# A change to a kernel

A Trainium2 kernel in raw Bass. Each change is traced through the code before it is run; then its result is given, and at the end why.

## The inputs

From the reference program:

~~~python
kernel_name = 'mk_vit_tower_d4_tok_img768_r4_85742b'
~~~

The reference program's inputs, by name, type and shape:

~~~text
x: float32 [64, 64, 64, 3]
L0_tok_W: float32 [768, 192]
L0_tok_b: float32 [192]
L0_tok_pos_emb: float32 [16, 192]
L0_attn_delay_weights: int32 [1, 192]
L0_attn_membrane_potentials: float32 [1, 192]
L0_attn_decay_constant: float32 []
L0_attn_Wq: float32 [192, 192]
L0_attn_Wk: float32 [192, 192]
L0_attn_Wv: float32 [192, 192]
L0_attn_Wo: float32 [192, 192]
L0_attn_bo: float32 [192]
L0_ffn_router_w: float32 [8, 192]
L0_ffn_router_b: float32 [8]
L0_ffn_expert_w: float32 [8, 192, 192]
L0_ffn_expert_b: float32 [8, 192]
L1_attn_Wqkv: float32 [576, 192]
L1_attn_Wproj: float32 [192, 192]
L1_attn_bproj: float32 [192]
L1_attn_s_q: float32 []
L1_attn_s_k: float32 []
L1_attn_s_v: float32 []
L1_attn_s_attn: float32 []
L1_attn_s_after: float32 []
L1_ffn_attn_q: float32 [4, 192, 768]
L1_ffn_attn_k: float32 [4, 192, 768]
L1_ffn_attn_v: float32 [4, 192, 768]
L1_ffn_attn_o: float32 [4, 768, 192]
L1_ffn_ffn_wi: float32 [4, 192, 768]
L1_ffn_ffn_wo: float32 [4, 768, 192]
L1_ffn_ln1: float32 [4, 192]
L1_ffn_ln2: float32 [4, 192]
L1_ffn_ln_f: float32 [192]
L1_ffn_rel_emb: float32 [32, 12]
L1_ffn_gate_w: float32 [2, 192, 8]
L1_ffn_moe_w1: float32 [2, 8, 192, 768]
L1_ffn_moe_w2: float32 [2, 8, 768, 192]
L2_attn_Wq: float32 [192, 192]
L2_attn_bq: float32 [192]
L2_attn_Wk: float32 [192, 192]
L2_attn_bk: float32 [192]
L2_attn_Wv: float32 [192, 192]
L2_attn_bv: float32 [192]
L2_attn_Wo: float32 [192, 192]
L2_attn_bo: float32 [192]
L2_ffn_Wr: float32 [16, 192]
L2_ffn_W1: float32 [16, 192, 768]
L2_ffn_b1: float32 [16, 768]
L2_ffn_W2: float32 [16, 768, 192]
L2_ffn_b2: float32 [16, 192]
L3_attn_wq: float32 [192, 192]
L3_attn_bq: float32 [192]
L3_attn_wk: float32 [192, 192]
L3_attn_bk: float32 [192]
L3_attn_wv: float32 [192, 192]
L3_attn_bv: float32 [192]
L3_attn_wo: float32 [192, 192]
L3_attn_bo: float32 [192]
L3_ffn_router_w: float32 [16, 192]
L3_ffn_w1: float32 [192, 3072]
L3_ffn_w2: float32 [3072, 192]
~~~

## The kernel

This version passes the check below. Parts that the changes do not touch are left out, as marked.

~~~python
from contextlib import ExitStack
import concourse.bass as bass
from concourse import mybir
import numpy as np
ALU = mybir.AluOpType
ACT = mybir.ActivationFunctionType
F32 = mybir.dt.float32
BF16 = mybir.dt.bfloat16
I32 = mybir.dt.int32
U32 = mybir.dt.uint32
AX_X = mybir.AxisListType.X
P = 128
BATCH, SEQ, DIM = 64, 16, 192
TOK = BATCH * SEQ
NT = TOK // P
CH = 96
HALF = 512
REST = DIM - P
SPLIT = 768 + 384
PATCH_CHUNKS = 8
FF = 768
FC = FF // P
# ... lines 23 to 25 left out
ROUND = 1.5 * 2.0 ** 23
S_RING, PT_RING, O_RING, P_RING = 3, 2, 3, 3
QUAD = 32
QUADS = P // QUAD
X_SLOTS, W_SLOTS, O_SLOTS = 3, 4, 3
ROW = DIM + REST + 2
C_TOKEN, C_SECOND = DIM + REST, DIM + REST + 1
# ... lines 33 to 45 left out
def allocate(nc, ctx):
    k = Kern()
    k.nc = nc
    def sb(name, shape, dt=F32):
        return ctx.enter_context(nc.sbuf_tensor(name, shape, dt))
    def sem(name):
        return ctx.enter_context(nc.semaphore(name))
    k.bank = [ctx.enter_context(nc.psum_tensor(f"bank{i}", [P, HALF], F32)) for i in range(8)]
    k.h = sb("h", [P, NT, DIM])
    k.z = sb("z", [P, NT, DIM])
    k.rows = sb("rows", [P, NT, ROW])
    k.xn = k.rows[:, :, 0:DIM]
    k.blank = sb("blank", [P, ROW])
    k.xTs = sb("xT", [P, 2, TOK])
# ... lines 60 to 73 left out
    k.before = [sb(f"before{n}", [P, n_e, n_e]) for n, n_e in enumerate((8, 16, 16))]
# ... lines 75 to 83 left out
    k.wrs = sb("wr", [P, 2, 16])
# ... lines 85 to 91 left out
    k.iota = sb("iota", [P, NB_MAX])
    k.sel = sb("sel", [P, 2, NT, 16])
    k.selb = sb("selb", [P, NT * 16], BF16)
    k.base = sb("base", [P, NT, 16])
    k.picked = sb("picked", [P, 2, NT, 16])
    k.plan = sb("plan", [P, 4, 16])
    k.place = sb("place", [P, 2, NT])
    k.place_i = sb("place_i", [P, 2, NT], U32)
# ... lines 100 to 107 left out
    k.w1s = [sb("w1_0", [P, 2 * FF])]
# ... lines 109 to 146 left out
def issue_loads(sp, k, loads, earlier=0):
# ... lines 148 to 153 left out
    def link(ins, n=1):
        count[0] += 1
        ins.then_inc(sem, 1)
        eng.wait_ge(sem, count[0])
# ... lines 158 to 287 left out
def attention_phase(k, units, width, dim, units_per_bank, heads_in, score, masks, value, ctx_out, prep=None,
                    loads=()):
# ... lines 290 to 375 left out
def out_projection_phase(k, tiles, chunks, rows, ctx, w, dst, bias, loads=()):
    nc = k.nc
    per_bank = min(chunks, 3)
    nb = chunks // per_bank
# ... lines 380 to 430 left out
    sa, pr, ptb = k.sa, k.pr, k.ptb
# ... lines 432 to 543 left out
def narrow_heads_attention(k, qT, kx, vx, near, ctxT, wo, dst, rest, loads=()):
# ... lines 545 to 566 left out
    compact_attention_phase(k, score, near.unsqueeze(1).broadcast_to([P, HEADS, QUAD]), value, ctx_copies, project,
                            dst, rest, loads, spread=False)
def rope_projection_phase(k, w, biases, rope, qT, kT, kx, vx, loads=()):
# ... lines 570 to 730 left out
def router_phase(k, n_e, top, norm, before, has_bias, want_T, loads=(), sparse=False, split=False, part=None):
# ... lines 732 to 736 left out
    with nc.Block(no_gpsimd_drain=True) as block:
# ... lines 738 to 741 left out
        def _(pe):
# ... lines 743 to 747 left out
            if sparse:
                pe.wait_ge(k.chosen, 1)
# ... lines 750 to 752 left out
                mm.then_inc(k.counted, 1)
# ... lines 754 to 757 left out
                mm.then_inc(k.counted, 1)
# ... lines 759 to 765 left out
        def _(act):
            act.wait_ge(k.std_in, 1)
            act.activation(ex, ex, ACT.Exp).then_inc(k.std_out, 1)
# ... lines 769 to 783 left out
def choose_experts(k, dve, link, n_e, top, norm, before, part, count_bank, rank_bank, sparse=True):
# ... lines 785 to 792 left out
    earlier = before[:].unsqueeze(1).broadcast_to(full)
# ... lines 794 to 800 left out
    if sparse:
        dve.tensor_scalar(k.selb[:, 0:NT * n_e].rearrange("p (t e) -> p t e", e=n_e), cw, float(top), None,
                          ALU.is_lt).then_inc(k.chosen, 1)
# ... lines 804 to 818 left out
    if sparse:
        dve.wait_ge(k.normed, 1)
        for c in range(2):
            link(dve.tensor_tensor(k.picked[:, c, :, 0:n_e], k.sel[:, c, :, 0:n_e], cw, ALU.mult))
            link(dve.tensor_reduce(k.gate[:, c, :], k.picked[:, c, :, 0:n_e], AX_X, ALU.add))
def plan_blocks(k, dve, link, n_e, before, part, count_bank, rank_bank):
    nb = blocks_for(n_e)
    used, first, end = (k.plan[:, i, 0:n_e] for i in range(3))
    dve.wait_ge(k.counted, 1)
    link(dve.tensor_scalar(used, count_bank[:, 0:n_e], 1.0 / P, (P - 1.0) / (2 * P), ALU.mult, ALU.add))
    link(dve.tensor_scalar(used, used, ROUND, None, ALU.add))
    link(dve.tensor_scalar(used, used, -ROUND, None, ALU.add))
# ... lines 831 to 847 stand in the diff
                           k.iota[:, 0:nb].unsqueeze(2).broadcast_to([P, nb, n_e]), ALU.is_le))
    mine, last = k.owner[:, 1:nb + 1], k.owner[:, 0:nb]
    source = k.source_f[:, 0:nb]
    link(dve.tensor_reduce(mine, passed, AX_X, ALU.add))
    link(dve.tensor_scalar(mine, mine, float(n_e - 1), None, ALU.min))
    link(dve.tensor_tensor(k.same[:, 0:nb], mine, last, ALU.is_equal))
# ... lines 854 to 859 stand in the diff
                            bass.IndirectOffsetOnAxis(ap=k.source[:, b:b + 1], axis=0),
                            bounds_check=weights.shape[0] - 1, oob_is_err=False
                            ).then_inc(k.expert_loaded[i % W_SLOTS], 16)
def send_rows(pool, k):
    for c in range(2):
        for t in range(NT):
            pool.indirect_dma_start(k.rows_in, bass.IndirectOffsetOnAxis(ap=k.place_i[:, c, t:t + 1], axis=0),
                                    k.rows[:, t, :], None).then_inc(k.sent, 16)
    pool.wait_ge(k.sent, 16 * 2 * NT)
def expert_blocks_phase(k, n_e, func, dst, weights, use_b1=False, send=False, bias=False, scale=None,
                        started=False, loads=()):
    nc = k.nc
    nb = blocks_for(n_e)
    halves = [slice(o * REST, (o + 1) * REST) for o in range(2)]
# ... lines 874 to 877 left out
    with nc.Block(no_gpsimd_drain=True) as block:
        @block.sync
        def _(sp):
            if send:
                sp.wait_ge(k.owner_known, 1)
            for b in range(X_SLOTS if started else 0, nb):
# ... lines 884 to 887 left out
                if 0 <= b - X_SLOTS < len(loads):
                    sp.dma_start(*loads[b - X_SLOTS]).then_inc(k.loaded, 16)
            sp.wait_ge(k.loaded, 16 * len(loads))
# ... lines 891 to 899 left out
        def _(pool):
# ... lines 901 to 914 left out
            for s in range(W_SLOTS):
                pool.wait_ge(k.expert_loaded[s], 16 * fills(nb - 1 - (nb - 1 - s) % W_SLOTS, W_SLOTS))
# ... lines 917 to 920 left out
        def _(pe):
            def turn(b):
                if fills(b, X_SLOTS) > 0:
                    pe.wait_ge(k.x_loaded[b % X_SLOTS], 16 * fills(b, X_SLOTS))
                if b >= 2:
                    pe.wait_ge(k.rows_copied, b - 1)
                for c in range(2):
                    mm = pe.transpose(k.bank[b % 2][:, c * P:(c + 1) * P],
                                      k.xg[b % X_SLOTS][:, c * P:(c + 1) * P], k.ident[:])
                mm.then_inc(k.rows_turned, 1)
            def first(b):
                w = k.ew[b % W_SLOTS]
                pe.wait_ge(k.rows_copied, b + 1)
                if fills(b, W_SLOTS) > 0:
                    pe.wait_ge(k.expert_loaded[b % W_SLOTS], 16 * fills(b, W_SLOTS))
                if b >= 2:
                    pe.wait_ge(k.hid_step, b - 1)
                for m in range(FC):
                    pe.matmul(hidden(b, m % 2)[:, m // 2 * P:(m // 2 + 1) * P], w[:, m * P:(m + 1) * P],
                              k.xgT[b % 2][:, 0, :], start=(m < 2), stop=False)
                for m in range(FC):
                    half = halves[m % 2]
                    mm = pe.matmul(hidden(b, m % 2)[:, m // 2 * P:(m // 2 + 1) * P],
                                   w[half, FF + m // 2 * P:FF + (m // 2 + 1) * P], k.xgT[b % 2][half, 1, :],
                                   start=False, stop=(m >= FC - 2))
                    if m >= FC - 2:
                        mm.then_inc(k.l1_done, 1)
            def second(b):
                w = k.ew[b % W_SLOTS]
                pe.wait_ge(k.hid_step, b + 1)
# ... lines 951 to 972 left out
        def _(act):
            for b in range(nb):
# ... lines 975 to 977 left out
                if use_b1:
                    for m in range(FC):
                        ins = act.activation(k.hg[b % 2][:, m, :], hidden(b, m % 2)[:, m // 2 * P:(m // 2 + 1) * P], func,
                                             bias=k.ew[b % W_SLOTS][:, EXPERT + m:EXPERT + m + 1])
                else:
                    for o in range(2):
                        ins = act.activation(k.hg[b % 2][:, o:FC:2, :],
# ... lines 985 to 1025 left out
def linear_experts_phase(k, w, n_e, loads=()):
    pairs = n_e // 2
# ... lines 1028 to 1064 left out
def hidden_phase(k, n_e, func, dst, expert, groups=((0, 1, 2, 3, 4, 5),), weighted=True, use_b1=False, loads=()):
# ... lines 1066 to 1068 left out
    units = 2 * slots
    n_g = len(groups)
    per_bank = min(n_g, 2)
    banks = 4 * (n_g // per_bank)
# ... lines 1073 to 1075 left out
    def first(pe, r, u):
        s, n = u // 2, u % 2
        if n == 0:
            pe.wait_ge(k.w_loaded[s], 16 + 16 * n_loads * r)
        for m in range(FC):
            g = (r * units + u) * FC + m
            pe.wait_ge(k.hid_step, g + 1)
            for c in range(2):
                mm = pe.matmul(k.bank[(u * FC + m) % 4][:], k.w1[s][:, c, m * P:(m + 1) * P],
                               k.xT[:, c, n * HALF:(n + 1) * HALF], start=(c == 0), stop=(c == 1))
            mm.then_inc(k.l1_done, 1)
    def second(pe, r, u):
# ... lines 1088 to 1100 left out
    with nc.Block(no_gpsimd_drain=True) as block:
# ... lines 1102 to 1129 left out
        def _(act):
            act.sem_inc(k.hid_step, 4)
            def body(r):
                for u in range(units):
                    act.wait_ge(k.acc_step, (r * units + u + 1) * unit_steps)
                    for m in range(FC):
# ... lines 1136 to 1139 left out
                        else:
                            ins = act.activation(k.hT[u % 2][:, m, :], src, func)
# ... lines 1142 to 1148 left out
        def _(dve):
            dve.sem_inc(k.acc_step, start)
            def body(r):
                for u in range(units):
                    for t in range(4):
                        tile = 4 * (u % 2) + t
                        for b in range(n_g // per_bank):
                            i = t * (n_g // per_bank) + b
                            dve.wait_ge(k.l2_done, (r * units + u) * banks + i + 1)
                            for j in range(per_bank):
# ... lines 1159 to 1162 left out
                                if weighted:
                                    col = (slots * r + u // 2) * n_g + b * per_bank + j
                                    ins = dve.scalar_tensor_tensor(out, src, k.cw[:, tile, bass.ds(col, 1)], out,
                                                                   ALU.mult, ALU.add)
                                else:
                                    ins = dve.tensor_tensor(out, src, out, ALU.add)
# ... lines 1169 to 1175 left out
def quant_projection_phase(k, w, qi, ki, qx, vx, loads=()):
    jobs = [(which, m, n) for which in range(2) for m in range(2) for n in range(2)]
    total = len(jobs) + NT // 2
    def place(i):
# ... lines 1180 to 1183 left out
    with k.nc.Block(no_gpsimd_drain=True) as block:
# ... lines 1185 to 1206 left out
        def _(dve):
            link = chain(dve, k.dve_step)
            link(dve.reciprocal(k.rscal[:], k.scal[:, 0:6]))
            for i in range(total):
                bank, rows, cols, col, _ = place(i)
# ... lines 1212 to 1221 left out
        def _(pool):
            pool.memset(vx[:], 0.0).then_inc(k.cleared, 1)
            pool.wait_ge(k.cleared, 1)
            for i in range(total):
                _, rows, cols, _, dst = place(i)
                pool.wait_ge(k.quant_a, i + 1)
                if dst is not None:
                    ins = pool.tensor_scalar(dst, k.tmp[i % 2][0:rows, 1, 0:cols], -ROUND, None, ALU.add)
                else:
                    for j in range(2):
# ... lines 1232 to 1234 left out
                        ins = pool.tensor_scalar(out, src, -ROUND, None, ALU.add)
# ... lines 1236 to 1245 left out
def quant_attention_phase(k, ki, qx, vx, near, wo, dst, rest):
# ... lines 1247 to 1259 left out
    with nc.Block(no_gpsimd_drain=True) as block:
# ... lines 1261 to 1297 left out
        def _(act):
            act.wait_ge(k.half_sum, 1)
            for t in range(NT):
# ... lines 1301 to 1309 left out
                for j in range(2):
                    ins = act.activation(attb[t % 2][quadrant(j), :, quadrant(j)], k.xr[t % 2][quadrant(j)], ACT.Identity,
# ... lines 1312 to 1314 left out
        def _(dve):
# ... lines 1316 to 1324 left out
            for s in range(NT + 2):
                t = s
                if t < NT:
                    x = k.xr[t % 2]
                    dve.wait_ge(k.exp_done, t + 1)
# ... lines 1330 to 1340 left out
                    if t >= 2:
                        dve.wait_ge(k.pv_done, t - 1)
                    for j in range(2, QUADS):
                        ins = dve.tensor_scalar(attb[t % 2][quadrant(j), :, quadrant(j)], x[quadrant(j)], -ROUND, None,
                                                ALU.add)
                    ins.then_inc(k.spread, 1)
                t = s - 1
                if 0 <= t < NT:
                    o = k.octx[t % 2]
                    dve.wait_ge(k.pv_done, t + 1)
                    if t >= 2:
                        dve.wait_ge(k.ctx_copied, t - 1)
# ... lines 1353 to 1355 left out
                if t >= 0:
                    dve.wait_ge(k.projected, t + 1)
                    dve.wait_ge(k.residual, t + 1)
                    dve.tensor_tensor(dst[:, t, :], p_bank(t), dst[:, t, :], ALU.add).then_inc(k.added, 1)
        @block.gpsimd
        def _(pool):
# ... lines 1362 to 1364 left out
            for t in range(NT):
# ... lines 1366 to 1370 left out
                if t >= 2:
                    pool.wait_ge(k.projected, t - 1)
                pool.tensor_scalar(k.ctxT[t % 2][:].rearrange("p c q -> p (c q)"), o[:], -ROUND,
                                   k.scal[:, C_SAFTER:C_SAFTER + 1], ALU.add, ALU.mult).then_inc(k.ctx_copied, 1)
    end_phase(k)
def t5_bias_phase(k, bias16):
    with k.nc.Block(no_gpsimd_drain=True) as block:
        @block.vector
        def _(dve):
            for half in range(2):
                cols = slice(half * SEQ, (half + 1) * SEQ)
# ... lines 1382 to 1384 left out
def t5_pair_phase(k, a_layer, b_layer, buf, z, loads):
    nc = k.nc
    units = 2 * NT
    pairs = [(k.bank[2 * i], k.bank[2 * i + 1]) for i in range(3)]
    score_bank, turn_bank = k.bank[6], k.bank[7]
    halves = [slice(o * REST, (o + 1) * REST) for o in range(2)]
    eps = 1e-6
    def layer(u):
        return (a_layer, b_layer)[u // NT]
    def tile(u):
        return z[:, u % NT, :]
    def turned_second(u):
        return buf.xb[u % 2][:] if u < NT else k.xTs[:, :, (u - NT) * P:(u - NT + 1) * P]
# ... lines 1398 to 1401 left out
    with nc.Block(no_gpsimd_drain=True) as block:
# ... lines 1403 to 1406 left out
        def _(pe):
            def features(pair, w, x):
                for m in range(FC):
                    pe.matmul(pair[m % 2][:, even(m)], w[:, m * P:(m + 1) * P], x[:, 0, :], start=(m < 2), stop=False)
                for m in range(FC):
                    half = halves[m % 2]
                    mm = pe.matmul(pair[m % 2][:, even(m)], w[half, FF + m // 2 * P:FF + (m // 2 + 1) * P],
                                   x[half, 1, :], start=False, stop=(m >= FC - 2))
                return mm
            def turn(u):
# ... lines 1417 to 1437 stand in the diff
                                  start=True, stop=False)
                    for o in range(2):
# ... lines 1440 to 1445 stand in the diff
                    if w >= 1:
                        pe.wait_ge(k.ffn_out, w)
                    for m in range(FC):
                        for j in range(QUADS):
                            rows = slice(j * QUAD, (j + 1) * QUAD)
                            mm = pe.matmul(score_bank[rows, m * 2 * QUAD:(m + 1) * 2 * QUAD], buf.qT[u % 2][:, m, rows],
                                           buf.kx[u % 2][:, m, :, rows], start=True, stop=True)
                    mm.then_inc(k.scores, 1)
                if 0 <= w < NT:
                    pe.wait_ge(k.second_kept, w + 1)
                    features(pairs[0], layer(w).wi, buf.xb[w % 2]).then_inc(k.l1_done, 1)
                if 0 <= a < units:
                    pe.wait_ge(k.spread, a + 1)
                    pe.wait_ge(k.v_kept_a, min(s + 1, units))
                    pe.wait_ge(k.v_kept_v, min(s + 1, units))
                    banks = pairs[1] + pairs[2]
                    for m in range(FC):
                        for o in range(2):
                            for j in range(QUADS):
                                rows = slice(j * QUAD, (j + 1) * QUAD)
                                mm = pe.matmul(banks[j][64 * o:64 * o + 64, m * QUAD:(m + 1) * QUAD],
# ... lines 1467 to 1479 stand in the diff
                    else:
                        pe.wait_ge(k.ffn_out, w)
                    if w < NT:
                        pe.wait_ge(k.relu_a, w + 1)
                        pe.wait_ge(k.relu_v, w + 1)
                        for m in range(FC):
                            mm = pe.matmul(score_bank[:, 0:DIM], buf.hT[w % 2][:, m, :], layer(w).wo2[:, m, :],
# ... lines 1487 to 1505 stand in the diff
                return act.activation(buf.junk[:, which, u % 2, :], tile(u), ACT.Square, accum_out=buf.ssq[:, which, u:u + 1])
            def keep_turned(dst, weights):
                for c in range(2):
                    ins = act.activation(dst[:, c, :], turn_bank[:, c * P:(c + 1) * P], ACT.Copy, scale=weights[:, c:c + 1])
                return ins
            for u in range(2):
# ... lines 1512 to 1517 stand in the diff
                    act.wait_ge(k.q_made, u + 1)
                    if u >= 2:
                        act.wait_ge(k.scores, u - 1)
# ... lines 1521 to 1582 stand in the diff
                    dve.wait_ge(k.projected, w + 1)
                    dve.tensor_tensor(tile(w), turn_bank[:, 0:DIM], tile(w), ALU.add).then_inc(k.added, 1)
                    norm(w, 1, k.scaled_second, k.normed_second)
                if u < units:
                    dve.wait_ge(k.k_made, u + 1)
                    if u >= 2:
                        dve.wait_ge(k.scores, u - 1)
                    else:
                        dve.wait_ge(k.cleared, 2 * u + 2)
# ... lines 1592 to 1599 stand in the diff
                        dve.wait_ge(k.pv_done, u - 1)
                    dve.tensor_copy(buf.v[u % 2][:, FF // 2:FF], pairs[2][1][:, 0:FF // 2]).then_inc(k.v_kept_v, 1)
                    dve.wait_ge(k.scores, u + 1)
                    if u >= 2:
                        dve.wait_ge(k.exp_done, u - 1)
                    sa = buf.sa[u % 2]
                    dve.tensor_tensor(sa[:], score_bank[:, 0:HEADS * QUAD].rearrange("p (h q) -> p h q", q=QUAD),
                                      k.t5_bias[:], ALU.add).then_inc(k.biased, 1)
                    dve.wait_ge(k.biased, u + 1)
                    dve.tensor_reduce(buf.nmax[:, u % 2, :], sa[:], AX_X, ALU.max).then_inc(k.max_done, 1)
                if 0 <= w < NT:
                    dve.wait_ge(k.l1_done, w + 1)
                    if w >= 2:
                        dve.wait_ge(k.l2_done, w - 1)
                    dve.tensor_scalar(buf.hT[w % 2][:, 1:FC:2, :], three(pairs[0][1]), 0.0, None,
                                      ALU.max).then_inc(k.relu_v, 1)
                if u < units:
                    pr = buf.pr[u % 2]
                    dve.wait_ge(k.exp_done, u + 1)
                    dve.tensor_reduce(buf.rsum[:, u % 2, :], pr[:], AX_X, ALU.add).then_inc(k.summed, 1)
# ... lines 1620 to 1622 left out
                    if u >= 2:
                        dve.wait_ge(k.pv_done, u - 1)
                    dve.transpose(buf.ptb[u % 2][:], pr[:]).then_inc(k.spread, 1)
                if w >= 0:
                    dve.wait_ge(k.l2_done, w + 1)
                    if w < NT:
                        ins = dve.tensor_tensor(tile(w), score_bank[:, 0:DIM], tile(w), ALU.add)
                    else:
                        ins = dve.tensor_copy(k.logits[:, w - NT, 0:8], score_bank[:, 0:8])
                    ins.then_inc(k.ffn_out, 1)
        @block.gpsimd
        def _(pool):
            per_head = [P, HEADS, QUAD]
            link = chain(pool, k.pool_step)
            def double(u, which, squared, scaled, doubled):
                root = buf.rstd[:, which, u:u + 1]
                pool.wait_ge(squared, u + 1)
                link(pool.tensor_scalar(root, buf.ssq[:, which, u:u + 1], 1.0 / DIM, eps, ALU.mult, ALU.add))
                pool.tensor_tensor(root, root, buf.power[:], ALU.pow).then_inc(scaled, 1)
                pool.wait_ge(scaled, u + 1)
# ... lines 1643 to 1650 stand in the diff
                    pool.wait_ge(k.cleared, 2 * i + o + 1)
            for s in range(units + 2):
# ... lines 1653 to 1660 stand in the diff
                    pool.tensor_tensor(sa[:], sa[:], buf.nmax[:, u % 2, :].unsqueeze(2).broadcast_to(per_head),
                                       ALU.subtract).then_inc(k.shifted, 1)
                    pool.wait_ge(k.inverted, u + 1)
                    pool.tensor_tensor(pr[:], pr[:], buf.rinv[:, u % 2, :].unsqueeze(2).broadcast_to(per_head),
                                       ALU.mult).then_inc(k.normalised, 1)
    end_phase(k)
def t5_choice_phase(k, part, weights, loads):
    nc = k.nc
    n_e, nb = 8, blocks_for(8)
    halves = [slice(o * REST, (o + 1) * REST) for o in range(2)]
    with nc.Block(no_gpsimd_drain=True) as block:
        @block.sync
        def _(sp):
            for dst, src in loads:
                sp.dma_start(dst, src).then_inc(k.loaded, 16)
# ... lines 1676 to 1680 left out
                sp.wait_ge(k.x_loaded[i], 16)
            sp.wait_ge(k.loaded, 16 * len(loads))
# ... lines 1683 to 1711 stand in the diff
                    i = 4 * n + t
                    if i >= 4:
                        pe.wait_ge(k.acc_step, i - 3)
                    for m in range(FC):
# ... lines 1716 to 1722 stand in the diff
                               start=(t == 0), stop=(t == NT - 1))
            mm.then_inc(k.counted, 1)
            width = NT * n_e
            for s in range(NT):
# ... lines 1727 to 1734 stand in the diff
        def _(act):
            act.wait_ge(k.std_in, 1)
            act.activation(k.ex[:, :, 0:n_e], k.ex[:, :, 0:n_e], ACT.Exp).then_inc(k.std_out, 1)
            for n in range(2):
                for m in range(FC):
                    i = n * FC + m
                    act.wait_ge(k.l1_done, i + 1)
                    act.activation(k.hT[n][:, m, :], k.bank[i % 4][:], ACT.Relu).then_inc(k.hid_step, 1)
# ... lines 1743 to 1750 left out
def build(nc, a, out, stop=99):
    with ExitStack() as ctx:
# ... lines 1753 to 1760 left out
        def tensor(stack, name, shape, dt=F32):
            return stack.enter_context(nc.sbuf_tensor(name, shape, dt))
# ... lines 1763 to 1775 left out
        def expert_slots(w1, w2, b1, base=0):
# ... lines 1777 to 1836 left out
        with stage() as st:
# ... lines 1838 to 1841 left out
            wo = tensor(st, "l1_wo", [P, 2, DIM])
# ... lines 1843 to 1854 left out
            quant_attention_phase(k, ki, qx, vx, near01[:], wo, k.h, k.bias)
        if stop <= 3:
            return store(k, out)
        with stage() as st:
            k.t5_bias = tensor(st, "t5_bias", [P, HEADS, QUAD])
            bias16 = tensor(st, "bias16", [P, HEADS, SEQ])
            one, two = Kern(), Kern()
            one.qkv = k.wA[:, 0:3 * SPLIT].rearrange("p (w n) -> p w n", w=3)
            two.qkv = tensor(st, "t5_qkv", [P, 3, SPLIT])
            one.wi, two.wi = tensor(st, "t5_wi", [P, SPLIT]), k.w1s[0][:, 0:SPLIT]
            one.wo2, two.wo2 = tensor(st, "t5_wo2", [P, FC, DIM]), k.w2[0]
            one.wo, two.wo = (tensor(st, f"t5_wo{i}", [P, FC, DIM]) for i in range(2))
# ... lines 1867 to 1878 stand in the diff
            with nc.Fori(0, 2) as r:
                with stage() as sub:
# ... lines 1881 to 1883 left out
                    buf.xa, buf.xb = ring("xa", [P, 2, P]), ring("xb", [P, 2, P])
                    buf.qT, buf.kx, buf.v = ring("qT", [P, FC, P]), ring("kx", [P, FC, 2, P]), ring("v", [P, FF])
                    buf.sa, buf.pr, buf.ptb = (ring(name, [P, HEADS, QUAD]) for name in ("sa", "pr", "ptb"))
                    buf.ctx, buf.hT = ring("ctx", [P, FC, P]), ring("hT", [P, FC, P])
                    buf.power = tensor(sub, "t5_power", [P, 1])
                    buf.junk = tensor(sub, "t5_junk", [P, 2, 2, DIM])
                    buf.ssq, buf.rstd = (tensor(sub, f"t5_{name}", [P, 2, 2 * NT]) for name in ("ssq", "rstd"))
# ... lines 1891 to 1897 stand in the diff
                    k.hT = [tensor(sub, f"t5_hidden{i}", [P, FC, HALF]) for i in range(2)]
                    k.rank_a = tensor(sub, "t5_ra", [P, NT * 64])
# ... lines 1900 to 1907 left out
        for level in (2, 3):
            with stage() as st:
# ... lines 1910 to 1913 left out
                wo = tensor(st, f"l{level}_wo", [CH, 2, DIM])
# ... lines 1915 to 1986 left out
    return np.repeat(v, P, axis=0)
def columns(v):
    return np.asarray(v).reshape(2, CH).T
def lay_out(i):
# ... lines 1991 to 2025 left out
    for n_e in (8, 16):
        nb = blocks_for(n_e)
# ... lines 2028 to 2046 left out
    q = np.arange(SEQ)
    rel = q[None, :] - q[:, None]
    dist = np.abs(rel)
# ... lines 2050 to 2056 stand in the diff
    a["t5_wi"] = np.stack([split_columns(i["L1_ffn_ffn_wi"][l], P) for l in layers])
    a["t5_wo2"] = np.stack([hidden_major(i["L1_ffn_ffn_wo"][l]) for l in layers])
    a["t5_ln1"] = np.stack([twice(i["L1_ffn_ln1"][l]) for l in layers])
    a["t5_ln2s"] = np.stack([twice(i["L1_ffn_ln2"][l]) for l in layers])
    a["t5_lnf"] = rows(i["L1_ffn_ln_f"])
    a["t5_gate"] = np.stack([split_rows(i["L1_ffn_gate_w"][m]) for m in range(2)])
    a["t5_moe"] = np.concatenate([np.concatenate([split_columns(w1, P), hidden_major(w2).reshape(P, -1)], axis=1)
                                  for w1, w2 in zip(i["L1_ffn_moe_w1"].reshape(16, DIM, FF),
                                                    i["L1_ffn_moe_w2"].reshape(16, FF, DIM))])
# ... lines 2066 to 2078 left out
    cols = []
# ... lines 2080 to 2098 left out
~~~

## The check

Each version is built for the chip and then run in the instruction-level simulator with its race detector on. The run must end, and the outputs must be finite and agree with the reference within bounds. A version can fail by a data race, a semaphore race, a deadlock, NaN or inf, wrong values, a read of memory that it has not written, or a refusal by the build. The simulator fills memory that was never written with NaN and refuses most reads of bytes that still belong to an earlier tile.

## Change 1, to the kernel above

~~~diff
--- before.py
+++ after.py
@@ -831,17 +831,6 @@
     square = k.rank_a[:, 0:n_e * n_e].rearrange("p (e f) -> p e f", f=n_e)
     link(dve.tensor_tensor(square, used.unsqueeze(1).broadcast_to([P, n_e, n_e]), before[:], ALU.mult))
     link(dve.tensor_reduce(first, square, AX_X, ALU.add))
-    dve.wait_ge(k.counted, 2)
-    base = k.base[:, :, 0:n_e]
-    link(dve.scalar_tensor_tensor(base, first.unsqueeze(1).broadcast_to([P, NT, n_e]), float(P),
-                                  rank_bank[:, 0:NT * n_e].rearrange("p (t e) -> p t e", e=n_e), ALU.mult, ALU.add))
-    for c in range(2):
-        link(dve.tensor_tensor(k.picked[:, c, :, 0:n_e], k.sel[:, c, :, 0:n_e], base, ALU.mult))
-        link(dve.tensor_reduce(k.place[:, c, :], k.picked[:, c, :, 0:n_e], AX_X, ALU.add))
-    link(dve.tensor_tensor(k.picked[:, 0, :, 0:n_e], k.sel[:, 1, :, 0:n_e],
-                           k.iota[:, 0:n_e].unsqueeze(1).broadcast_to([P, NT, n_e]), ALU.mult))
-    link(dve.tensor_reduce(k.rows[:, :, C_SECOND], k.picked[:, 0, :, 0:n_e], AX_X, ALU.add))
-    dve.tensor_copy(k.place_i[:], k.place[:]).then_inc(k.chosen, 1)
     link(dve.tensor_tensor(end, first, used, ALU.add))
     passed = k.rank_b[:, 0:nb * n_e].rearrange("p (b e) -> p b e", e=n_e)
     link(dve.tensor_tensor(passed, end.unsqueeze(1).broadcast_to([P, nb, n_e]),
@@ -854,6 +843,17 @@
     link(dve.tensor_scalar(source, mine, float(P), part, ALU.mult, ALU.add))
     link(dve.tensor_tensor(k.same[:, 0:nb], k.same[:, 0:nb], k.cont[0 if n_e == 8 else 1][:], ALU.mult))
     dve.tensor_tensor(k.source[:, 0:nb], source, k.same[:, 0:nb], ALU.add).then_inc(k.chosen, 1)
+    dve.wait_ge(k.counted, 2)
+    base = k.base[:, :, 0:n_e]
+    link(dve.scalar_tensor_tensor(base, first.unsqueeze(1).broadcast_to([P, NT, n_e]), float(P),
+                                  rank_bank[:, 0:NT * n_e].rearrange("p (t e) -> p t e", e=n_e), ALU.mult, ALU.add))
+    for c in range(2):
+        link(dve.tensor_tensor(k.picked[:, c, :, 0:n_e], k.sel[:, c, :, 0:n_e], base, ALU.mult))
+        link(dve.tensor_reduce(k.place[:, c, :], k.picked[:, c, :, 0:n_e], AX_X, ALU.add))
+    link(dve.tensor_tensor(k.picked[:, 0, :, 0:n_e], k.sel[:, 1, :, 0:n_e],
+                           k.iota[:, 0:n_e].unsqueeze(1).broadcast_to([P, NT, n_e]), ALU.mult))
+    link(dve.tensor_reduce(k.rows[:, :, C_SECOND], k.picked[:, 0, :, 0:n_e], AX_X, ALU.add))
+    dve.tensor_copy(k.place_i[:], k.place[:]).then_inc(k.chosen, 1)
 def fetch_expert(pool, k, i, nb, weights):
     b = sorted_block(i, nb)
     pool.indirect_dma_start(k.ew[i % W_SLOTS][:, 0:weights.shape[1]], None, weights,
@@ -1417,21 +1417,27 @@
                 pe.transpose(turn_bank[:, 0:P], k.rows[:, u % NT, 0:P], k.ident[:])
                 return pe.transpose(turn_bank[:, P:2 * P], k.rows[:, u % NT, P:C_TOKEN], k.ident[:])
             for s in range(-1, units + 2):
-                u, a, w = s, s - 1, s - 2
+                u, a, w, n = s, s - 1, s - 2, s + 1
                 if 0 <= u < units:
                     qkv, x = layer(u).qkv, buf.xa[u % 2]
+                    if u == NT:
+                        pe.wait_ge(k.loaded, 16 * len(loads))
                     pe.wait_ge(k.first_kept, u + 1)
-                    if w >= 1 and w - 1 < NT:
-                        pe.wait_ge(k.relu_a, w)
-                        pe.wait_ge(k.relu_v, w)
                     features(pairs[0], qkv[:, 0, :], x).then_inc(k.q_made, 1)
-                    if u >= 2:
-                        pe.wait_ge(k.ctx_copied, u - 1)
+                if 0 <= w < units:
+                    pe.wait_ge(k.ctx_copied, w + 1)
+                    for m in range(FC):
+                        mm = pe.matmul(turn_bank[:, 0:DIM], buf.ctx[w % 2][:, m, :], layer(w).wo[:, m, :],
+                                       start=(m == 0), stop=(m == FC - 1))
+                    mm.then_inc(k.projected, 1)
+                if 0 <= u < units:
                     features(pairs[1], qkv[:, 1, :], x).then_inc(k.k_made, 1)
-                if 0 <= w < units:
-                    pe.wait_ge(k.normed_second, w + 1)
-                    pe.wait_ge(k.doubled_second, w + 1)
-                    turn(w).then_inc(k.turned_second, 1)
+                if n < units:
+                    pe.wait_ge(k.normed_first, n + 1)
+                    pe.wait_ge(k.doubled_first, n + 1)
+                    if w >= 0:
+                        pe.wait_ge(k.added, w + 1)
+                    turn(n).then_inc(k.turned_first, 1)
                 if 0 <= u < units:
                     for o in range(2):
                         pe.matmul(pairs[2][o][:, 0:FF // 2], x[:, 0, :], qkv[:, 2, o * FF // 2:(o + 1) * FF // 2],
@@ -1440,6 +1446,13 @@
                         mm = pe.matmul(pairs[2][o][:, 0:FF // 2], x[halves[o], 1, :], qkv[halves[o], 2, FF:SPLIT],
                                        start=False, stop=True)
                     mm.then_inc(k.v_made, 1)
+                if 0 <= w < units:
+                    pe.wait_ge(k.normed_second, w + 1)
+                    pe.wait_ge(k.doubled_second, w + 1)
+                    if n < units:
+                        pe.wait_ge(k.first_kept, n + 1)
+                    turn(w).then_inc(k.turned_second, 1)
+                if 0 <= u < units:
                     pe.wait_ge(k.q_kept, u + 1)
                     pe.wait_ge(k.k_kept_a, u + 1)
                     pe.wait_ge(k.k_kept_v, u + 1)
@@ -1467,13 +1480,6 @@
                                                buf.v[a % 2][rows, (2 * m + o) * 64:(2 * m + o + 1) * 64],
                                                buf.ptb[a % 2][rows, 2 * m + o, :], start=True, stop=True)
                     mm.then_inc(k.pv_done, 1)
-                n = s + 1
-                if n < units:
-                    pe.wait_ge(k.normed_first, n + 1)
-                    pe.wait_ge(k.doubled_first, n + 1)
-                    if w >= 0:
-                        pe.wait_ge(k.second_kept, w + 1)
-                    turn(n).then_inc(k.turned_first, 1)
                 if 0 <= w < units:
                     if u < units:
                         pe.wait_ge(k.biased, u + 1)
@@ -1487,19 +1493,10 @@
                                            start=(m == 0), stop=(m == FC - 1))
                     else:
                         pe.wait_ge(k.second_kept, w + 1)
-                        if w == NT:
-                            pe.wait_ge(k.loaded, 16 * len(loads))
-                        x = turned_second(w)
-                        pe.matmul(score_bank[:, 0:8], x[:, 0, :], k.wrs[:, 0, 0:8], start=True, stop=False)
-                        mm = pe.matmul(score_bank[:, 0:8], x[0:REST, 1, :], k.wrs[0:REST, 1, 0:8], start=False, stop=True)
+                        x2 = turned_second(w)
+                        pe.matmul(score_bank[:, 0:8], x2[:, 0, :], k.wrs[:, 0, 0:8], start=True, stop=False)
+                        mm = pe.matmul(score_bank[:, 0:8], x2[0:REST, 1, :], k.wrs[0:REST, 1, 0:8], start=False, stop=True)
                     mm.then_inc(k.l2_done, 1)
-                if 0 <= a < units:
-                    pe.wait_ge(k.ctx_copied, a + 1)
-                    pe.wait_ge(k.first_kept, min(s + 2, units))
-                    for m in range(FC):
-                        mm = pe.matmul(turn_bank[:, 0:DIM], buf.ctx[a % 2][:, m, :], layer(a).wo[:, m, :],
-                                       start=(m == 0), stop=(m == FC - 1))
-                    mm.then_inc(k.projected, 1)
         @block.scalar
         def _(act):
             def square(u, which):
@@ -1512,6 +1509,15 @@
                 square(u, 0).then_inc(k.squared_first, 1)
             act.wait_ge(k.turned_first, 1)
             keep_turned(buf.xa[0], layer(0).ln1).then_inc(k.first_kept, 1)
+            def keep_context(a):
+                act.wait_ge(k.pv_done, a + 1)
+                if a >= 2:
+                    act.wait_ge(k.projected, a - 1)
+                banks = pairs[1] + pairs[2]
+                for j in range(QUADS):
+                    ins = act.activation(buf.ctx[a % 2][:, :, j * QUAD:(j + 1) * QUAD],
+                                         banks[j][:, 0:FC * QUAD].rearrange("p (m q) -> p m q", q=QUAD), ACT.Copy)
+                ins.then_inc(k.ctx_copied, 1)
             for s in range(units + 2):
                 u, a, w, n = s, s - 1, s - 2, s + 1
                 if u < units:
@@ -1521,62 +1527,59 @@
                     for o in range(2):
                         ins = act.activation(buf.qT[u % 2][:, o:FC:2, :], three(pairs[0][o]), ACT.Copy)
                     ins.then_inc(k.q_kept, 1)
+                if 0 <= w < units:
+                    act.wait_ge(k.added, w + 1)
+                    square(w, 1).then_inc(k.squared_second, 1)
+                if u < units:
                     act.wait_ge(k.k_made, u + 1)
                     if u < 2:
                         act.wait_ge(k.cleared, 2 * u + 2)
                     for o in range(2):
                         ins = act.activation(buf.kx[u % 2][halves[o], 0:FC:2, o, :], three(pairs[1][0])[halves[o]], ACT.Copy)
                     ins.then_inc(k.k_kept_a, 1)
-                if 0 <= w < units:
-                    act.wait_ge(k.turned_second, w + 1)
-                    if 2 <= w < NT:
-                        act.wait_ge(k.l1_done, w - 1)
-                    if w == NT:
+                if n < units:
+                    act.wait_ge(k.turned_first, n + 1)
+                    if n >= 2:
+                        act.wait_ge(k.v_made, n - 1)
+                    if n == NT:
                         act.wait_ge(k.loaded, 16 * len(loads))
-                    keep_turned(turned_second(w), layer(w).ln2).then_inc(k.second_kept, 1)
+                    keep_turned(buf.xa[n % 2], layer(n).ln1).then_inc(k.first_kept, 1)
+                if n + 1 < units:
+                    if n + 1 >= NT:
+                        act.wait_ge(k.ffn_out, n + 2 - NT)
+                    square(n + 1, 0).then_inc(k.squared_first, 1)
                 if u < units:
                     act.wait_ge(k.v_made, u + 1)
                     if u >= 2:
                         act.wait_ge(k.pv_done, u - 1)
                     act.activation(buf.v[u % 2][:, 0:FF // 2], pairs[2][0][:, 0:FF // 2], ACT.Copy).then_inc(k.v_kept_a, 1)
+                if 0 <= w < units:
+                    act.wait_ge(k.turned_second, w + 1)
+                    if 2 <= w < NT:
+                        act.wait_ge(k.l1_done, w - 1)
+                    keep_turned(turned_second(w), layer(w).ln2).then_inc(k.second_kept, 1)
+                if w >= NT and a < units:
+                    keep_context(a)
+                if u < units:
+                    act.wait_ge(k.shifted, u + 1)
+                    if u >= 2:
+                        act.wait_ge(k.spread, u - 1)
+                    act.activation(buf.pr[u % 2][:], buf.sa[u % 2][:], ACT.Exp).then_inc(k.exp_done, 1)
                 if 0 <= w < NT:
                     act.wait_ge(k.l1_done, w + 1)
                     if w >= 2:
                         act.wait_ge(k.l2_done, w - 1)
                     act.activation(buf.hT[w % 2][:, 0:FC:2, :], three(pairs[0][0]), ACT.Relu).then_inc(k.relu_a, 1)
-                if u < units:
-                    act.wait_ge(k.shifted, u + 1)
-                    if u >= 2:
-                        act.wait_ge(k.spread, u - 1)
-                    act.activation(buf.pr[u % 2][:], buf.sa[u % 2][:], ACT.Exp).then_inc(k.exp_done, 1)
-                if 0 <= a < units:
-                    act.wait_ge(k.pv_done, a + 1)
-                    if a >= 2:
-                        act.wait_ge(k.projected, a - 1)
-                    banks = pairs[1] + pairs[2]
-                    for j in range(QUADS):
-                        ins = act.activation(buf.ctx[a % 2][:, :, j * QUAD:(j + 1) * QUAD],
-                                             banks[j][:, 0:FC * QUAD].rearrange("p (m q) -> p m q", q=QUAD), ACT.Copy)
-                    ins.then_inc(k.ctx_copied, 1)
-                if n < units:
-                    act.wait_ge(k.turned_first, n + 1)
-                    if n >= 2:
-                        act.wait_ge(k.v_made, n - 1)
-                    keep_turned(buf.xa[n % 2], layer(n).ln1).then_inc(k.first_kept, 1)
-                if n + 1 < units:
-                    if n + 1 >= NT:
-                        act.wait_ge(k.ffn_out, n + 2 - NT)
-                    square(n + 1, 0).then_inc(k.squared_first, 1)
-                if 0 <= a < units:
-                    act.wait_ge(k.added, a + 1)
-                    square(a, 1).then_inc(k.squared_second, 1)
+                if w < NT and a >= 0:
+                    keep_context(a)
         @block.vector
         def _(dve):
             def norm(u, which, scaled, normed):
                 dve.wait_ge(scaled, u + 1)
                 dve.tensor_scalar(k.xn[:, u % NT, :], tile(u), buf.rstd[:, which, u:u + 1], None,
                                   ALU.mult).then_inc(normed, 1)
-            norm(0, 0, k.scaled_first, k.normed_first)
+            for u in range(2):
+                norm(u, 0, k.scaled_first, k.normed_first)
             for s in range(units + 2):
                 u, w = s, s - 2
                 if w >= 0:
@@ -1592,8 +1595,8 @@
                     for o in range(2):
                         ins = dve.tensor_copy(buf.kx[u % 2][halves[o], 1:FC:2, o, :], three(pairs[1][1])[halves[o]])
                     ins.then_inc(k.k_kept_v, 1)
-                if s + 1 < units:
-                    norm(s + 1, 0, k.scaled_first, k.normed_first)
+                if s + 2 < units:
+                    norm(s + 2, 0, k.scaled_first, k.normed_first)
                 if u < units:
                     dve.wait_ge(k.v_made, u + 1)
                     if u >= 2:
@@ -1643,8 +1646,9 @@
                 pool.tensor_scalar(k.rows[:, u % NT, DIM:C_TOKEN], z[:, u % NT, P:DIM], root, None,
                                    ALU.mult).then_inc(doubled, 1)
             link(pool.memset(buf.power[:], -0.5))
-            double(0, 0, k.squared_first, k.scaled_first, k.doubled_first)
-            pool.wait_ge(k.doubled_first, 1)
+            for u in range(2):
+                double(u, 0, k.squared_first, k.scaled_first, k.doubled_first)
+            pool.wait_ge(k.doubled_first, 2)
             for i in range(2):
                 for o in range(2):
                     pool.memset(buf.kx[i][halves[1 - o], :, o, :], 0.0).then_inc(k.cleared, 1)
@@ -1653,8 +1657,8 @@
                 u, w = s, s - 2
                 if w >= 0:
                     double(w, 1, k.squared_second, k.scaled_second, k.doubled_second)
-                if s + 1 < units:
-                    double(s + 1, 0, k.squared_first, k.scaled_first, k.doubled_first)
+                if s + 2 < units:
+                    double(s + 2, 0, k.squared_first, k.scaled_first, k.doubled_first)
                 if u < units:
                     sa, pr = buf.sa[u % 2], buf.pr[u % 2]
                     pool.wait_ge(k.max_done, u + 1)
@@ -1683,29 +1687,28 @@
         @block.gpsimd
         def _(pool):
             pool.wait_ge(k.chosen, 2)
+            for i in range(W_SLOTS):
+                fetch_expert(pool, k, i, nb, weights)
+            pool.wait_ge(k.chosen, 3)
             send_rows(pool, k)
             pool.sem_inc(k.owner_known, 1)
-            pool.wait_ge(k.chosen, 3)
-            for i in range(W_SLOTS):
-                fetch_expert(pool, k, i, nb, weights)
             for i in range(W_SLOTS):
                 pool.wait_ge(k.expert_loaded[i], 16)
             pool.dma_reset(k.sem_range)
         @block.tensor
         def _(pe):
-            def first(n):
+            def first(n, m):
                 cols = slice(n * HALF, (n + 1) * HALF)
-                for m in range(0, FC, 2):
-                    i = n * FC + m
-                    if i >= 4:
-                        pe.wait_ge(k.hid_step, i - 2)
-                    banks = [k.bank[(i + o) % 4][:] for o in range(2)]
-                    for o in range(2):
-                        pe.matmul(banks[o], k.w1s[0][:, (m + o) * P:(m + o + 1) * P], k.xTs[:, 0, cols],
-                                  start=True, stop=False)
-                    for o in range(2):
-                        pe.matmul(banks[o], k.w1s[0][halves[o], FF + m // 2 * P:FF + (m // 2 + 1) * P],
-                                  k.xTs[halves[o], 1, cols], start=False, stop=True).then_inc(k.l1_done, 1)
+                i = n * FC + m
+                if i >= 4:
+                    pe.wait_ge(k.hid_step, i - 2)
+                banks = [k.bank[(i + o) % 4][:] for o in range(2)]
+                for o in range(2):
+                    pe.matmul(banks[o], k.w1s[0][:, (m + o) * P:(m + o + 1) * P], k.xTs[:, 0, cols],
+                              start=True, stop=False)
+                for o in range(2):
+                    pe.matmul(banks[o], k.w1s[0][halves[o], FF + m // 2 * P:FF + (m // 2 + 1) * P],
+                              k.xTs[halves[o], 1, cols], start=False, stop=True).then_inc(k.l1_done, 1)
             def second(n):
                 pe.wait_ge(k.hid_step, (n + 1) * FC)
                 for t in range(4):
@@ -1716,7 +1719,7 @@
                         mm = pe.matmul(k.bank[4 + t][:, 0:DIM], k.hT[n][:, m, t * P:(t + 1) * P], k.w2[0][:, m, :],
                                        start=(m == 0), stop=(m == FC - 1))
                     mm.then_inc(k.l2_done, 1)
-            first(0)
+            first(0, 0)
             pe.wait_ge(k.chosen, 1)
             for t in range(NT):
                 mm = pe.matmul(k.bank[4][:, 0:n_e], k.onesb[:], k.selb[:, t * n_e:(t + 1) * n_e],
@@ -1727,8 +1730,9 @@
                 mm = pe.matmul(k.bank[5][:, s * n_e:width], (k.onesb if s else k.tri)[:],
                                k.selb[:, 0:width - s * n_e], start=(s == 0), stop=(s == NT - 1))
             mm.then_inc(k.counted, 1)
-            first(1)
-            pe.wait_ge(k.chosen, 2)
+            for i in range(2, 2 * FC, 2):
+                first(i // FC, i % FC)
+            pe.wait_ge(k.chosen, 3)
             second(0)
             second(1)
         @block.scalar
@@ -1867,12 +1871,9 @@
             one.ln1, two.ln1 = (tensor(st, f"t5_ln1{i}", [P, 2]) for i in range(2))
             one.ln2, two.ln2 = tensor(st, "t5_ln2", [P, 2]), k.ln2s
             def pair_loads(first):
-                second = first + 1
                 return ([(one.qkv[:, i, :], a["t5_wqkv"][first, :, i, :]) for i in range(3)]
-                        + [(one.wo[:], a["t5_wo"][first]), (one.wi[:], a["t5_wi"][first]), (one.wo2[:], a["t5_wo2"][first])]
-                        + [(two.qkv[:, i, :], a["t5_wqkv"][second, :, i, :]) for i in range(3)]
-                        + [(two.wo[:], a["t5_wo"][second]), (one.ln1[:], a["t5_ln1"][first]),
-                           (two.ln1[:], a["t5_ln1"][second]), (one.ln2[:], a["t5_ln2s"][first])])
+                        + [(one.wo[:], a["t5_wo"][first]), (one.wi[:], a["t5_wi"][first]), (one.wo2[:], a["t5_wo2"][first]),
+                           (one.ln1[:], a["t5_ln1"][first]), (one.ln2[:], a["t5_ln2s"][first])])
             norm_phase(k, k.h, 1e-5, loads=pair_loads(0) + [(bias16[:], a["t5_bias16"]), (k.bias[:], a["t5_lnf"])])
             t5_bias_phase(k, bias16)
             t5_start_phase(k)
@@ -1891,7 +1892,8 @@
                     buf.nmax, buf.rsum, buf.rinv = (tensor(sub, f"t5_{name}", [P, 2, HEADS])
                                                     for name in ("nmax", "rsum", "rinv"))
                     t5_pair_phase(k, one, two, buf, k.z,
-                                  loads=[(two.wi, a["t5_wi"][2 * r + 1]), (two.wo2[:], a["t5_wo2"][2 * r + 1]),
+                                  loads=[(two.qkv[:], a["t5_wqkv"][2 * r + 1]), (two.wo[:], a["t5_wo"][2 * r + 1]),
+                                         (two.ln1[:], a["t5_ln1"][2 * r + 1]), (two.wi, a["t5_wi"][2 * r + 1]), (two.wo2[:], a["t5_wo2"][2 * r + 1]),
                                          (two.ln2[:], a["t5_ln2s"][2 * r + 1]), (k.wrs[:, :, 0:8], a["t5_gate"][r]),
                                          clear_rows(blocks_for(8))])
                 with stage() as sub:
@@ -2050,7 +2052,7 @@
     large = 8 + (np.log(np.maximum(dist, 1).astype(np.float32) / 8) / np.log(16) * 8).astype(np.int32)
     bucket = (rel > 0) * 16 + np.where(dist < 8, dist, np.minimum(large, 15))
     a["t5_bias16"] = np.concatenate([i["L1_ffn_rel_emb"][bucket].transpose(0, 2, 1)] * (P // SEQ), axis=0)
-    layers = (0, 1, 2, 3, 3, 3)
+    layers = (0, 1, 2, 3, 3)
     a["t5_wqkv"] = np.stack([np.stack([split_columns(i[f"L1_ffn_attn_{c}"][l], by) for c, by in (("q", P), ("k", P), ("v", FF // 2))],
                                         axis=1) for l in layers])
     a["t5_wo"] = np.stack([hidden_major(i["L1_ffn_attn_o"][l]) for l in layers])
~~~

### Trace

1. Inventory in diff order.
 - `plan_blocks`: the base/place/`place_i` group moves behind the `source` write. The second increment of `chosen` now follows `k.source`, the third `k.place_i`.
 - PE of `t5_pair_phase`: the relu waits before q features go. The projection moves from slot a+1 to slot w+2. `turn(n)` and `turn(w)` move, and turn_bank gets new waits. PE waits on `loaded` at u == NT.
 - Act: `keep_context`, new order of square, first_kept, second_kept and Exp.
 - DVE and Pool: first norm two units ahead, prologue of two.
 - `t5_choice_phase`: Pool fetches at chosen 2, sends at 3. `first(n, m)` is split. PE waits chosen 3.
 - `pair_loads` loses two.qkv, two.wo and two.ln1, which move to the pair phase loads. `layers` has 5 entries.

2. `plan_blocks`. `first` is linked before both groups. `end`, `passed` and `source` never read `base`, `picked` or `place`. `k.rows[:, :, C_SECOND]` is linked before the `place_i` copy, so increment 3 covers `place_i` and the row column. The later gate code rewrites `k.picked`, whose last read is a linked reduce. The `source` add is not linked, but the instructions after it do not touch its output. Closed.

3. pairs[0]. Does q of unit u overwrite hidden sums of w-1 that are still being read? In slot s-1 PE ran `pe.wait_ge(k.relu_a, w + 1)` and the relu_v twin with that slot's w, giving counts s-2 now. Slot 5: unit 2's hidden was waited for in slot 4 with count 3. Once w-1 >= NT there is no wi product, and the q_kept wait before scores covers the bank. Closed.

4. pairs[1] and pairs[2]. Slot s-1 wrote PV of unit s-2 there. Slot s now waits `ctx_copied, w + 1` = s-1 before k features, the same number as the removed `u - 1`. At s=2 it is 1. At s=16 PV(15) follows ctx_copied 15. At s=0 and 1 no context exists. PV(a) also follows k_kept and v_kept. Closed.

5. turn_bank in a middle slot, s=5: projection(3), `turn(6)`, `turn(3)`.
 - Before projection(3), the last use is turn(2) second in slot 4, read by Act; slot 4's `second_kept, w + 1` is 3. Covered.
 - turn(6) waits added 4, so the DVE read is over.
 - turn(3) waits first_kept 7.
 - First slots: turn(0) in s=-1; first_kept 1 before turn(1); first_kept 2 before turn(2); first_kept 3 in slot 2 before projection(0).
 - Last slots, s=15 to 17: n >= 16, so only normed_second and doubled_second stand between projection and `turn(w)`. normed_second needs scaled_second, squared_second and then added, which is the DVE read of the bank. For w >= NT the logits branch waits second_kept before the next projection. Closed.

6. SBUF rings. `xa[n % 2]` is rewritten after v_made n-1, which is unit n-2: slot 5 writes xa[0] for 6 after v_made 5, unit 4. `ctx[a % 2]` waits projected a-1, unit a-2. Act's split is `w < NT and a >= 0` for s=1..9, a=0..8, and `w >= NT and a < units` for s=10..16, a=9..15; all 16 once. xb still waits l1_done w-1.

7. Rows and z. First norm s+2 uses row (s+2)%8, second norm row (s-2)%8: four apart. The earlier reader of row (s+2)%8 is turn of w=s-6, ordered through the chain that Act's turned waits begin. Layer two: unit 8 is squared in slot 6 after `ffn_out, n + 2 - NT` = 1, which is unit 0, finished in slot 2. Unit 15 is squared in slot 13 after ffn_out 8, unit 7 from slot 9. Right tile values.

8. Deadlock, slot s. Act square(w,1) needs added: DVE needs projected: PE needs ctx_copied s-1 from Act's slot s-1. That context needs pv_done of the same earlier slot, which PE issues before its relu waits. turn(n) needs normed_first and doubled_first s+2, issued in slot s-1 or the prologue (slot 0 needs 2, and the prologue gives 2). Act square(n+1) precedes DVE norm(s+2). Act's new `keep_context` before Exp in s >= 10 needs PV(a), which needs spread from slot s-1 and v_kept s+1, issued earlier by Act and DVE. Exp then needs shifted: DVE reaches max_done from scores without the context. In s <= 9 Exp comes before relu_a; its shifted value does not depend on relu. DVE gives max_done before waiting on l1. No cycle.

9. Load readiness. PE waits loaded before qkv of unit 8. Its two.wo use (slot 10) and wrs use come later. Act waits at n == NT before ln1 of unit 8, so ln2s in slot 10 follows too. `two.qkv[:]` is [P,3,SPLIT] like `t5_wqkv[2r+1]`. The indices are 1 and 3. If the omitted next-pair call passes 2r+2, it reaches 4, the last of five entries. `qkv` and `x` for the split v block stay bound from the same slot; `x2` avoids a rename clash.

10. Choice phase. `range(2, 12, 2)` gives (0,2),(0,4),(1,0),(1,2),(1,4), with (0,0) before. At i=4 hid_step 2 frees banks 0,1; at i=10 hid_step 8 frees banks 2,3. l1_done still totals 12. PE reaches counts before waiting on hidden steps. `second` writes banks 4 and 5 only after chosen 3, which follows `base`'s read of rank_bank; count 2 would no longer have been enough. Pool fetches after `source` and sends after `place_i` and C_SECOND; owner_known comes after sent. Where the `k.ew` slots lie is in lines left out; the printed lines show no overlap with the counting buffers.

11. Other users of `plan_blocks`. Router waits in lines 732 to 783 are left out apart from chosen 1 and std_in 1, and so are lines 901 to 914. Nothing printed shows a consumer still assuming the old meaning of chosen 2. Growth of SBUF is nil, since no tensor is added.

12. Weighing. The riskiest new accesses are the three reuses of turn_bank in a slot, closed by `pe.wait_ge(k.added, w + 1)`, `pe.wait_ge(k.first_kept, n + 1)` and second_kept. The Trainium skill's PSUM page asks for guarding per bank and quadrant, and these waits guard the whole bank. The remaining doubt is in unseen consumers of chosen and the placement of the expert slots. The forecast is a pass.

Verdict before the run: it passes the check (chance of passing: 84 in 100).

### Result

The version failed with a data race.

~~~text
PsumBankConflict: PSUM bank conflict (core 0): PE WRITE(bank4) and the earlier Activation READ(bank4) both use PSUM bank 4, partitions 0-31, and nothing orders them: the earlier instruction is Activation instruction #109 and engine PE is only synchronized with Activation instructions through #108.
Prior Instruction I-4730 : ACT Activation wait:S[v_made]>=1 out=[dt.float32@t5_v0_set:[[768, 128], [1, 384]]] in=[dt.float32@bank4_set:[[512, 128], [1, 384]], 0, 1, 0] func=ActivationFunctionType.Copy  update:S[v_kept_a]++1
Current Instruction I-2604 :  PE Matmult out=[dt.float32@bank4_set:[[512, 128], [1, 384]]] in=[dt.float32@wA_set+2304:[[4608, 128], [1, 384]], dt.float32@t5_xa1_set:[[256, 128], [1, 128]]] start_tensor_calc=True stop_tensor_calc=False tile_size=(128, 128) tile_position=(0, 0) 
~~~

## Trying a fix

PE writes `pairs[2][0]` (bank4) for unit 1 while Act may still read V of unit 0 there: the prior instruction carries `v_made` >= 1 and `v_kept_a`. In slot 1 PE is synchronized with Act only through #108; the read is #109. Formerly `first_kept` 2 followed Act's V copy and Exp, so it covered both V copies. Act's `keep_turned(buf.xa[n % 2], ...)` now precedes the V copy, and the `square` before that copy is the last Act work PE learns of. Step 4 asked only for contexts. PE's own `v_kept` waits start at a = 0, slot 1, after the V products. From unit 2 they cover the previous V. A repair needs both V copies before unit 1's products; DVE's bank5 read has the same gap. Waiting there keeps Act's new order.

~~~diff
--- before.py
+++ after.py
@@ -1440,4 +1440,7 @@
                     turn(n).then_inc(k.turned_first, 1)
                 if 0 <= u < units:
+                    if u >= 1:
+                        pe.wait_ge(k.v_kept_a, u)
+                        pe.wait_ge(k.v_kept_v, u)
                     for o in range(2):
                         pe.matmul(pairs[2][o][:, 0:FF // 2], x[:, 0, :], qkv[:, 2, o * FF // 2:(o + 1) * FF // 2],
~~~

Count u means units 0 to u-1 are copied, so at u = 1 both banks are free. Both copies stand in slot u-1 of Act and DVE and need only PE work already issued, so no cycle arises; from u = 2 the waits repeat counts already held. The score bank in slot 1 is covered by `k_kept_v` 2, which follows `biased` 1. What remains is a fault hidden later, mainly left-out consumers of `chosen`; a pass is more likely. Chance of passing: 83 in 100.

The patched version passed the check.

The run confirms that the two waits remove the reported conflict and that no other fault shows in the check; the patched version was not run on a chip. The bank 5 wait was not tried alone. The patch cures the fault. From u = 2 its waits add no order; at u = 1 V products can no longer overlap unit 0's copies. Waiting for `v_kept_v` only before the `o` = 1 product would also serve.

## Why change 1 failed

The deciding rule is that two engines' accesses to one PSUM bank and quadrant must be ordered. It stands in the message and in the Trainium skill's PSUM page. That page says an actual overlap on a chip raises `PSUM_COLLISION` and mostly gives the reader wrong data. Nothing printed excludes it.

Before the change DVE's copy was covered indirectly: Exp needed `shifted`, hence `max_done`, which DVE issued after that copy.

The trace in hindsight. Step 4 went wrong. It says "At s=0 and 1 no context exists. PV(a) also follows k_kept and v_kept. Closed." The false part is "Closed": the step treated PV results as the only earlier contents of `pairs[2]` and did not ask what orders the V products of unit 1 after the copies of unit 0's V.

Running PE for s=0 gives a = -1, so `pe.wait_ge(k.v_kept_a, min(s + 1, units))` is skipped. Listing slot 0 of the other engines then shows what is issued ahead of the copies: on Activation first_kept for unit 1 and the square of unit 2, on DVE `norm(s + 2, ...)`.

Step 1 mentioned the new Activation order, but no step asked which reads the old `first_kept` wait had covered. Step 12 consequently named turn_bank as the riskiest place and missed banks 4 and 5 at u = 1.

To carry over. When a change moves a semaphore increment earlier in an engine's order, list the accesses that used to precede it and now follow it. For each one whose bytes, or PSUM bank and quadrant, another engine uses in a conflicting way after waiting on that semaphore, check that some other order still holds, and add a wait where none does. Do this for the first trips too, where guards such as `0 <= a` skip the usual waits.
